# A change to a kernel

A Trainium2 kernel in Tile. Each change is traced through the code before it is run; then its result is given, and at the end why.

## The inputs

From the reference program:

~~~python
kernel_name = 'mk_adaln_d1_jaxref_r4_52f4b9'
_drawn_inputs = setup_inputs
def setup_inputs(seed: int=0):
    np.random.seed(seed)
    _w = jnp.asarray
    def _L0_attn_setup():
        import jax, jax.numpy as jnp
        import numpy as np
        EPS = 1e-15
        HEAD_DIM = 32
        PAD_VAL = 1.0
        key = jax.random.key(seed)
        k1, k2, k3, k4 = jax.random.split(key, 4)
        B, N, C = (2, 1024, 512)
        s = 1.0 / np.sqrt(C).astype(np.float32)
        x = jax.random.normal(k1, (B, N, C), jnp.float32)
        w_qkv = jax.random.normal(k2, (3 * C, C), jnp.float32) * s
        w_proj = jax.random.normal(k3, (C, C), jnp.float32) * s
        b_proj = jax.random.normal(k4, (C,), jnp.float32) * 0.01
        return {'x': x, 'w_qkv': w_qkv, 'w_proj': w_proj, 'b_proj': b_proj}
    _L0_attn_in = _L0_attn_setup()
    def _L0_ffn_setup():
        import jax, jax.numpy as jnp
        import numpy as np
        TOP_K = 2
        key = jax.random.key(seed)
        ks = jax.random.split(key, 4)
        G, S, F, E, H = (4, 512, 512, 8, 512)
        return {'x': jax.random.normal(ks[0], (G, S, F), dtype=jnp.float32), 'router_logits': jax.random.normal(ks[1], (F, E), dtype=jnp.float32) * 0.02, 'gating_einsum': jax.random.normal(ks[2], (E, 2, H, F), dtype=jnp.float32) * 0.02, 'linear': jax.random.normal(ks[3], (E, H, F), dtype=jnp.float32) * 0.02, 'per_expert_scale': jnp.ones((E,), dtype=jnp.float32), 'router_scale': jnp.ones((F,), dtype=jnp.float32)}
    _L0_ffn_in = _L0_ffn_setup()
    _L0_c = _w((lambda *s: np.random.randn(*s).astype(np.float32) * 0.05)(2, 512))
    _L0_wmod = _w((lambda *s: np.random.randn(*s).astype(np.float32) * 0.05)(512, 6 * 512) * 512 ** (-0.5))
    _d = {'L0_attn_x': _L0_attn_in['x'], 'L0_attn_w_qkv': _L0_attn_in['w_qkv'], 'L0_attn_w_proj': _L0_attn_in['w_proj'], 'L0_attn_b_proj': _L0_attn_in['b_proj'], 'L0_ffn_router_logits': _L0_ffn_in['router_logits'], 'L0_ffn_gating_einsum': _L0_ffn_in['gating_einsum'], 'L0_ffn_linear': _L0_ffn_in['linear'], 'L0_ffn_per_expert_scale': _L0_ffn_in['per_expert_scale'], 'L0_ffn_router_scale': _L0_ffn_in['router_scale'], 'L0_c': _L0_c, 'L0_wmod': _L0_wmod}
    _x0 = _d['L0_attn_x']
    _d['L0_attn_x'] = jax.random.normal(jax.random.fold_in(jax.random.key(seed), 1), (2, 4096, 512), dtype=_x0.dtype)
    del _x0
    return _d
def setup_inputs(seed=0):
    import zlib
    import numpy as np
    out = dict(_drawn_inputs(seed))
    spreads = {'L0_ffn_per_expert_scale': (1.0, 0.6), 'L0_ffn_router_scale': (1.0, 0.6)}
    factors = {'L0_attn_w_qkv': 8.0,
     'L0_attn_w_proj': 7.993,
     'L0_attn_b_proj': 8.0,
     'L0_ffn_router_logits': 6.807,
     'L0_ffn_gating_einsum': 5.853,
     'L0_ffn_linear': 5.858,
     'L0_c': 4.628,
     'L0_wmod': 4.646}
    for name, (base, spread) in spreads.items():
        noise = np.random.default_rng([zlib.crc32(name.encode()), seed]).standard_normal(out[name].shape)
        drawn = base * np.exp(spread * noise) if base else spread * noise
        out[name] = jnp.asarray(drawn.astype(out[name].dtype))
    for name, factor in factors.items():
        out[name] = (out[name] * factor).astype(out[name].dtype)
    return out
~~~

## The kernel

This version passes the check below. Parts that the changes do not touch are left out, as marked.

~~~python
from contextlib import ExitStack
import concourse.bass as bass
import concourse.tile as tile
from concourse import mybir
from concourse.bass import IndirectOffsetOnAxis
from concourse.masks import make_identity
from concourse._compat import with_exitstack
FP = mybir.dt.float32
I32 = mybir.dt.int32
AF = mybir.ActivationFunctionType
ALU = mybir.AluOpType
AX = mybir.AxisListType
PSUM = bass.MemoryType.PSUM
DRAM = bass.MemoryType.DRAM
P = 128
B, N, C = 2, 4096, 512
HEADS, HD = 16, 32
E, TOPK, H = 8, 2, 512
KC = C // P
HC = H // P
TB = 512
NT = TB // P
NTOK = B * N
NBLK = N // TB
GH = P // HD
# ... lines 26 to 31 stand in the diff
DEN_EPS = 1e-15
MASKED = -3.0e38
@with_exitstack
def adaln_linear_attention_moe_kernel(
    ctx: ExitStack,
    tc: tile.TileContext,
    x: bass.AP,
    wqkv: bass.AP,
    wproj: bass.AP,
# ... lines 41 to 47 stand in the diff
    wmod: bass.AP,
    out: bass.AP,
):
    nc = tc.nc
    const = ctx.enter_context(tc.tile_pool(name="const", bufs=1))
    dram = ctx.enter_context(tc.tile_pool(name="dram", bufs=1, space=DRAM))
    h2_d = dram.tile([NTOK + TB, C], FP, tag="h2d", name="h2_d")
    map_d = dram.tile([E * CAP + TB, 2], FP, tag="mapd", name="map_d")
    ident = const.tile([P, P], FP, tag="ident", name="ident")
    make_identity(nc, ident)
    ones = const.tile([P, P], FP, tag="ones", name="ones")
# ... lines 59 to 65 left out
    nc.gpsimd.affine_select(
        out=head_mask, in_=ones[:, 0:GH], compare_op=ALU.is_ge, fill=0.0, base=0,
        pattern=[[-HD, GH]], channel_multiplier=1,
    )
    nc.gpsimd.affine_select(
        out=head_mask, in_=head_mask, compare_op=ALU.is_ge, fill=0.0, base=HD - 1,
# ... lines 72 to 77 left out
    def iota(shape, pattern, mult, tag, pool=const):
        ti = pool.tile(shape, I32, tag=tag + "i", name=tag + "_i")
        nc.gpsimd.iota(ti, pattern=pattern, base=0, channel_multiplier=mult)
        tf = pool.tile(shape, FP, tag=tag, name=tag)
        nc.vector.tensor_copy(tf, ti)
        return tf
    iota_e = iota([P, E], [[1, E]], 0, "iota_e")
    iota_e8 = const.tile([P, E], FP, tag="iota_e8", name="iota_e8")
    nc.vector.tensor_scalar(iota_e8, iota_e, float(E), None, ALU.add)
    iota_tok = iota([P, TOPK, NT], [[0, TOPK], [1, NT]], NT, "iota_tok")
    scatters = []
# ... lines 89 to 94 stand in the diff
        sm = st.enter_context(tc.tile_pool(name="sm", bufs=2))
        ps_t = st.enter_context(tc.tile_pool(name="ps_t", bufs=2, space=PSUM))
        ps_m = st.enter_context(tc.tile_pool(name="ps_m", bufs=5, space=PSUM))
        ps_s = st.enter_context(tc.tile_pool(name="ps_s", bufs=1, space=PSUM))
        def big(name):
            return wk.tile([P, KC, TB], FP, tag="big", name=name, bufs=5)
        def row(tag, name, bufs):
            return wk.tile([P, C], FP, tag=tag, name=name, bufs=bufs)
        def bank(name):
            return ps_m.tile([P, 512], FP, tag="mm", name=name)
        cnd = wp.tile([P, KC, B], FP, tag="cnd", name="cnd")
        nc.sync.dma_start(out=cnd, in_=cond)
        xin = {}
        def load_x(b, i):
            r0 = b * N + i * TB
            xt = wk.tile([P, NT, C], FP, tag="x", name=f"x_{b}_{i}", bufs=2)
            nc.sync.dma_start(
                out=xt, in_=x[r0 : r0 + TB, :].rearrange("(p t) c -> p t c", t=NT)
            )
            xin[(b, i)] = xt
        def chunks(src):
            return src.rearrange("(k p) n -> p k n", p=P)
        load_x(0, 0)
        def load_mod(m):
            wm = big(f"wm_{m}")
# ... lines 120 to 123 left out
        for c0 in (C, 0):
            nc.sync.dma_start(
                out=wqk_sb[:, :, c0 : c0 + C], in_=chunks(wqkv[:, c0 : c0 + C])
# ... lines 127 to 136 left out
        nc.vector.tensor_scalar(rs, rs, float(C) ** -0.5, None, ALU.mult)
        for k in range(KC):
            nc.vector.tensor_scalar(rl[:, k, :], rl[:, k, :], rs[:, k : k + 1], None, ALU.mult)
        silu = wp.tile([P, KC, B], FP, tag="silu", name="silu")
        nc.scalar.activation(silu, cnd, AF.Silu)
        def mod_row(m):
            wm = wm_of.pop(m) if m in wm_of else load_mod(m)
            pm = bank(f"pm_{m}")
            for k in range(KC):
                nc.tensor.matmul(
                    pm[0:B, :], silu[:, k, :], wm[:, k, :],
                    start=(k == 0), stop=(k == KC - 1),
                )
            return pm[0:B, :]
        modc = wp.tile([P, 2, KC, B], FP, tag="modc", name="modc")
        for m in range(2):
            mrow_sb = wk.tile([B, C], FP, tag="modrow", name=f"modrow_{m}", bufs=3)
            nc.vector.tensor_scalar(mrow_sb, mod_row(m), float(m), None, ALU.add)
            pc = ps_t.tile([P, 512], FP, tag="tr", name=f"pmc_{m}")
            for k in range(KC):
                nc.tensor.transpose(
                    pc[:, k * B : (k + 1) * B],
                    mrow_sb[:, k * P : (k + 1) * P],
                    ident[0:B, 0:B],
                )
            nc.vector.tensor_copy(
                modc[:, m], pc[:, 0 : KC * B].rearrange("p (k b) -> p k b", k=KC)
            )
        rows_d = dram.tile([4, B * C], FP, tag="rowsd", name="rows_d")
        ga = wp.tile([P, B, C], FP, tag="ga", name="ga")
        sb = wp.tile([P, B, C], FP, tag="sb", name="sb")
        cb1 = wp.tile([P, B, C], FP, tag="cb1", name="cb1")
        bg = wp.tile([P, B, C], FP, tag="bg", name="bg")
        def clamp_gate(dst, src, name):
            mag = wk.tile([B, C], FP, tag="modrow", name=f"mag_{name}", bufs=3)
            nc.scalar.activation(mag, src, AF.Abs)
            nc.vector.tensor_scalar(mag, mag, 0.25, None, ALU.max)
            nc.vector.tensor_scalar(dst, src, 0.0, 2.0, ALU.is_ge, ALU.mult)
            nc.vector.scalar_tensor_tensor(dst, dst, -1.0, mag, ALU.add, ALU.mult)
        def modulation_rows():
            for m, dst in ((2, ga), (3, sb), (4, cb1), (5, gb)):
                pr = mod_row(m)
                r = wk.tile([B, C], FP, tag="modrow", name=f"modrow_{m}", bufs=3)
                if m in (2, 5):
                    clamp_gate(r, pr, m)
                else:
                    nc.vector.tensor_scalar(r, pr, float(m == 4), None, ALU.add)
                d = rows_d[m - 2 : m - 1, :]
                nc.sync.dma_start(out=d.rearrange("o (b c) -> (o b) c", b=B), in_=r)
                nc.sync.dma_start(
                    out=dst.rearrange("p b c -> p (b c)"), in_=d.partition_broadcast(P)
                )
            for b in range(B):
                nc.vector.tensor_tensor(bg[:, b], bproj_sb, ga[:, b], ALU.mult)
        def padding():
            padi = wk.tile([P, TB], I32, tag="xh", name="padi", bufs=8)
            nc.gpsimd.iota(padi, pattern=[[1, TB]], base=NTOK, channel_multiplier=0)
            padm = big("padm")[:, 0:2, :].rearrange("p a (j s) -> p (a j) s", s=2)
            nc.gpsimd.memset(padm, 0.0)
            nc.vector.tensor_copy(padm[:, :, 0], padi)
            nc.sync.dma_start(
                out=map_d[0 : P * TB, :].rearrange("(p j) s -> p (j s)", j=TB),
                in_=padm.rearrange("p j s -> p (j s)"),
            )
            nc.sync.dma_start(
                out=map_d[E * CAP : E * CAP + TB, :].rearrange("(o j) s -> o (j s)", o=1),
                in_=padm[0:1].rearrange("p j s -> p (j s)"),
            )
            zeros = big("zeros").rearrange("p t c -> p (t c)")
            nc.gpsimd.memset(zeros, 0.0)
            for dst in (h2_d, out):
                nc.sync.dma_start(
# ... lines 209 to 214 stand in the diff
            s6 = sm.tile([P, NT, nc.vector.BN_STATS_DIM], FP, tag="bn6", name=f"bn6_{name}")
            mv = sm.tile([P, NT, 2], FP, tag="mv", name=f"mv_{name}", bufs=4)
            for t in range(NT):
                nc.vector.bn_stats(s6[:, t, :], src[:, t, :])
                nc.vector.bn_aggr(mv[:, t, :], s6[:, t, :])
            nc.scalar.activation(mv[:, :, 1], mv[:, :, 1], AF.Sqrt, bias=eps_ln)
            nc.vector.reciprocal(mv[:, :, 1], mv[:, :, 1])
            return mv
        prepared = {}
        def prepare(b, i):
# ... lines 225 to 229 left out
            for t in range(NT):
                h = row("xh", f"xh_{b}_{i}_{t}", 8)
                nc.vector.tensor_scalar(
                    h, xt[:, t, :], mv[:, t, 0:1], mv[:, t, 1:2], ALU.subtract, ALU.mult
                )
                xh.append(h)
            hT = big(f"hT_{b}_{i}")
            for k in range(KC):
                pt = ps_t.tile([P, 512], FP, tag="tr", name=f"pt_{b}_{i}_{k}")
                for t in range(NT):
                    nc.tensor.transpose(
                        pt[:, t * P : (t + 1) * P], xh[t][:, k * P : (k + 1) * P], ident
                    )
                nc.scalar.activation(
                    hT[:, k, :], pt, AF.Identity,
                    bias=modc[:, 0, k, b : b + 1], scale=modc[:, 1, k, b : b + 1],
                )
            prepared[(b, i)] = (xh, hT)
        def first(b, i, acc, ksum):
            xh, hT = prepared.pop((b, i))
            ks = []
            def product(dst, t, c0):
                for k in range(KC):
                    nc.tensor.matmul(
                        dst, hT[:, k, t * P : (t + 1) * P], wqk_sb[:, k, c0 : c0 + C],
                        start=(k == 0), stop=(k == KC - 1),
                    )
            for t in range(NT):
                pk = bank(f"pk_{b}_{i}_{t}")
                product(pk, t, C)
                kt = row("k", f"k_{b}_{i}_{t}", 5)
                nc.scalar.activation(kt, pk, AF.Relu)
                ks.append(kt)
                if i == 0 and t == 0:
                    nc.vector.tensor_copy(ksum, kt)
                else:
                    nc.vector.tensor_tensor(ksum, ksum, kt, ALU.add)
                yield
            for t in range(NT):
                pq = bank(f"pq_{b}_{i}_{t}")
                product(pq, t, 0)
                qt = row("qo", f"q_{b}_{i}_{t}", 3)
                nc.scalar.activation(qt, pq, AF.Relu)
                r0 = (b * NBLK + i) * P
                nc.sync.dma_start(out=q_d[r0 : r0 + P, t * C : (t + 1) * C], in_=qt)
                yield
            for g in range(KC):
                pa = bank(f"pa_{b}_{i}_{g}")
# ... lines 278 to 284 left out
                else:
                    nc.vector.tensor_tensor(acc[:, g, :], pa, acc[:, g, :], ALU.add)
                yield
            xt = xin.pop((b, i))
            nc.vector.tensor_tensor(
                xt, xt, bg[:, b].unsqueeze(1).to_broadcast([P, NT, C]), ALU.add
            )
            r0 = b * N + i * TB
            nc.sync.dma_start(
                out=xb_d[r0 : r0 + TB, :].rearrange("(p t) c -> p t c", t=NT), in_=xt
            )
        def load_weights(src, name):
            w = big(name)
            nc.sync.dma_start(out=w, in_=chunks(src))
            return w
        def merge(b, acc, ksum):
            wv = load_weights(wqkv[:, 2 * C : 3 * C], f"wv_{b}")
            wo = load_weights(wproj, f"wo_{b}")
            pks = bank(f"pks_{b}")
            nc.tensor.matmul(pks, ones, ksum, start=True, stop=True)
            kall = wp.tile([P, C], FP, tag="kall", name=f"kall_{b}", bufs=2)
            nc.scalar.copy(kall, pks)
# ... lines 307 to 332 left out
            for g in range(KC):
                pg = bank(f"pgm_{b}_{g}")
# ... lines 335 to 340 left out
        def attend(b, i, kall, gm):
            r0 = b * N + i * TB
# ... lines 343 to 365 left out
            def turn(t):
                qt = qs.pop(t)
                pt = ps_t.tile([P, 512], FP, tag="tr", name=f"pqt_{b}_{i}_{t}")
                for g in range(KC):
                    nc.tensor.transpose(
                        pt[:, g * P : (g + 1) * P], qt[:, g * P : (g + 1) * P], ident
                    )
                qT = row("tT", f"qT_{b}_{i}_{t}", 4)
                nc.scalar.copy(qT, pt)
                qs[t] = qT
# ... lines 376 to 396 left out
        def second_norm(b, i):
            xt = xatt.pop((b, i))
            r0 = b * N + i * TB
# ... lines 400 to 413 left out
            def turn(t):
                pt = ps_t.tile([P, 512], FP, tag="tr", name=f"ph_{b}_{i}_{t}")
                for k in range(KC):
                    nc.tensor.transpose(
                        pt[:, k * P : (k + 1) * P], h2[:, t, k * P : (k + 1) * P], ident
                    )
                h2T = row("tT", f"h2T_{b}_{i}_{t}", 4)
                nc.scalar.copy(h2T, pt)
                turned[t] = h2T
# ... lines 423 to 443 left out
        def route(blk, plg, ssq):
# ... lines 445 to 457 left out
            nc.vector.tensor_reduce(m, d, AX.X, ALU.max)
            nc.vector.tensor_tensor(d, d, over_e(m), ALU.subtract)
# ... lines 460 to 462 left out
            nc.vector.tensor_reduce(s, pr, AX.X, ALU.add)
            nc.vector.reciprocal(s, s)
            nc.vector.tensor_tensor(pr, pr, over_e(s), ALU.mult)
# ... lines 466 to 469 left out
            nc.vector.tensor_scalar(eq, d, 0.0, None, ALU.is_ge)
            for k in range(TOPK):
                if k:
                    nc.vector.scalar_tensor_tensor(d, oh[:, 0], MASKED, d, ALU.mult, ALU.add)
                    m2 = tl([P, NT], "m2")
                    nc.vector.tensor_reduce(m2, d, AX.X, ALU.max)
                    nc.vector.tensor_tensor(eq, d, over_e(m2), ALU.is_equal)
                nc.vector.scalar_tensor_tensor(
                    cand, eq, -float(E), over_t(iota_e8), ALU.mult, ALU.add
                )
                nc.vector.tensor_reduce(idx[:, k], cand, AX.X, ALU.min)
                nc.vector.tensor_tensor(oh[:, k], over_t(iota_e), over_e(idx[:, k]), ALU.is_equal)
            both = tl([P, NT, E], "both")
            nc.vector.tensor_tensor(both, oh[:, 0], oh[:, 1], ALU.add)
            pre = tl([P, NT, E], "pre")
            nc.vector.tensor_copy(pre[:, 0], cum)
            for t in range(1, NT):
                nc.vector.tensor_tensor(pre[:, t], pre[:, t - 1], both[:, t - 1], ALU.add)
            nc.vector.tensor_tensor(cum, pre[:, NT - 1], both[:, NT - 1], ALU.add)
# ... lines 489 to 497 left out
            def chosen(src, tag):
                prod = sm.tile([P, TOPK, NT * E], FP, tag="prod", name=f"prod_{tag}_{blk}")
                nc.vector.tensor_tensor(
                    prod, src, oh.rearrange("p k t e -> p k (t e)"), ALU.mult
                )
                got = tl([P, TOPK, NT], tag)
                nc.vector.tensor_reduce(
                    got, prod.rearrange("p k (t e) -> p k t e", t=NT), AX.X, ALU.add
                )
                return got
            def over_k(a):
                return a.unsqueeze(1).to_broadcast([P, TOPK, NT * E])
            rank = chosen(over_k(prk[:, 0 : NT * E]), "rank")
            slot = sm.tile([P, TOPK, NT], I32, tag="slot", name=f"slot_{blk}", bufs=3)
            nc.vector.scalar_tensor_tensor(slot, idx, float(CAP), rank, ALU.mult, ALU.add)
            pk = chosen(over_k(pr.rearrange("p t e -> p (t e)")), "pk")
            ren = tl([P, NT], "ren")
            nc.vector.tensor_tensor(ren, pk[:, 0], pk[:, 1], ALU.add)
# ... lines 516 to 520 left out
            nc.vector.tensor_tensor(
                prod,
                oh.rearrange("p k t e -> p (k t) e"),
                pes_sb.unsqueeze(1).to_broadcast([P, TOPK * NT, E]),
                ALU.mult,
            )
            sc = tl([P, TOPK, NT], "sc")
            nc.vector.tensor_reduce(sc.rearrange("p k t -> p (k t)"), prod, AX.X, ALU.add)
            nc.vector.tensor_tensor(
                pk, pk, ren.unsqueeze(1).to_broadcast([P, TOPK, NT]), ALU.mult
            )
            pair = sm.tile([P, TOPK, NT, 2], FP, tag="pair", name=f"pair_{blk}", bufs=3)
            nc.vector.tensor_tensor(pair[:, :, :, 1], pk, sc, ALU.mult)
            nc.vector.tensor_scalar(
                pair[:, :, :, 0], iota_tok, float(blk * TB), None, ALU.add
            )
            for k in range(TOPK):
                for t in range(NT):
                    ins = nc.gpsimd.indirect_dma_start(
                        out=map_d,
                        out_offset=IndirectOffsetOnAxis(ap=slot[:, k, t : t + 1], axis=0),
                        in_=pair[:, k, t, :],
                        in_offset=None,
                    )
                    tc.declare_no_dep(ins.ins, group="slots", reason="disjoint slots")
                    tc.add_to_no_dep_group("slots", ins.ins)
                    scatters.append(ins.ins)
# ... lines 548 to 553 stand in the diff
                    sums[b] = (
                        wp.tile([P, KC, C], FP, tag="acc", name=f"acc_{b}"),
                        wp.tile([P, C], FP, tag="ksum", name=f"ksum_{b}"),
                    )
                steps = first(b, i, *sums[b])
                if n == 0:
                    for _ in range(2 * NT):
                        next(steps)
                        yield
                    modulation_rows()
                if n + 1 < len(order):
# ... lines 565 to 570 stand in the diff
            for n in range(len(order) + 1):
                going = []
                if n < len(order):
                    b, i = order[n]
                    if b not in merged:
                        merged[b] = merge(b, *sums.pop(b))
                    going.append(attend(b, i, *merged[b]))
                if n:
                    going.append(second_norm(*order[n - 1]))
                for _ in range(NT + 2):
                    for g in going:
                        next(g)
                    yield
        a, z = firsts(), seconds()
        per_block = 3 * NT
        for _ in range(NBLK * per_block):
            next(a)
        for _ in range((NBLK - 1) * (NT + 2)):
            next(z)
            for _ in range(2):
                next(a, None)
        for _ in a:
            pass
        for _ in z:
            pass
        ptot = ps_s.tile([P, 512], FP, tag="sm", name="ptot")
        nc.tensor.matmul(ptot[:, 0:E], ones, cum, start=True, stop=True)
        tot = const.tile([P, E], FP, tag="tot", name="tot")
        nc.vector.tensor_copy(tot, ptot[:, 0:E])
    mt = ctx.enter_context(tc.tile_pool(name="mt", bufs=1))
    gw = ctx.enter_context(tc.tile_pool(name="gw", bufs=2))
    ew = ctx.enter_context(tc.tile_pool(name="ew", bufs=2))
    pe_t = ctx.enter_context(tc.tile_pool(name="pe_t", bufs=2, space=PSUM))
    pe_g = ctx.enter_context(tc.tile_pool(name="pe_g", bufs=4, space=PSUM))
    pe_y = ctx.enter_context(tc.tile_pool(name="pe_y", bufs=2, space=PSUM))
    def meta(shape, tag, dt=FP):
        return mt.tile(shape, dt, tag=tag, name=tag)
    iota_p = iota([P, 1], [[0, 1]], 1, "iota_p", mt)
    tri = iota([P, E, E], [[1, E], [-1, E]], 0, "tri", mt)
    nc.vector.tensor_scalar(tri, tri, 0.0, None, ALU.is_ge)
    def units_of(count, width, name):
        most = CAP // width
        marks = iota([P, most], [[width, most]], 0, "marks" + name, mt)
        below = meta([P, E, most], "below" + name)
        nc.vector.tensor_tensor(
            below,
            marks.unsqueeze(1).to_broadcast([P, E, most]),
            count.unsqueeze(2).to_broadcast([P, E, most]),
            ALU.is_lt,
        )
        n = meta([P, E], "n" + name)
        nc.vector.tensor_reduce(n, below, AX.X, ALU.add)
        return n
    def sums_to(n, name):
        upto = meta([P, E, E], "upto" + name)
        nc.vector.tensor_tensor(upto, tri, n.unsqueeze(1).to_broadcast([P, E, E]), ALU.mult)
        ends = meta([P, E], "ends" + name)
        nc.vector.tensor_reduce(ends, upto, AX.X, ALU.add)
        return ends
    def places(ends, length, name):
        iota_j = iota([P, length], [[1, length]], 0, "iota_j" + name, mt)
        ends_j = ends.unsqueeze(1).to_broadcast([P, length, E])
        past = meta([P, length, E], "past" + name)
        nc.vector.tensor_tensor(
            past, ends_j, iota_j.unsqueeze(2).to_broadcast([P, length, E]), ALU.is_le
        )
        ej = meta([P, length], "ej" + name)
        nc.vector.tensor_reduce(ej, past, AX.X, ALU.add)
        before = meta([P, length, E], "before" + name)
        nc.vector.tensor_tensor(before, past, ends_j, ALU.mult)
        lj = meta([P, length], "lj" + name)
        nc.vector.tensor_reduce(lj, before, AX.X, ALU.max)
        nc.vector.tensor_tensor(lj, iota_j, lj, ALU.subtract)
        return ej, lj
    tot1 = meta([P, E], "tot1")
    nc.vector.tensor_scalar(tot1, tot, float(1 - TB), None, ALU.add)
    nbig = units_of(tot1, TB, "b")
    ends_b = sums_to(nbig, "b")
    ej_b, lj_b = places(ends_b, NBIG, "b")
    used = meta([P, E], "used")
    nc.vector.tensor_tensor(used, ends_b, nbig, ALU.subtract)
    nc.vector.tensor_scalar(used, used, float(NBIG), None, ALU.min)
    nc.vector.scalar_tensor_tensor(used, ends_b, float(NBIG), used, ALU.min, ALU.subtract)
    rest = meta([P, E], "rest")
    nc.vector.scalar_tensor_tensor(rest, used, float(-TB), tot, ALU.mult, ALU.add)
    nsmall = units_of(rest, P, "s")
    ends_s = sums_to(nsmall, "s")
    ej_s, lj_s = places(ends_s, NSMALL, "s")
    first = meta([P, NSMALL, E], "first")
    skip = meta([P, E], "skip")
    nc.vector.tensor_scalar(skip, used, float(TB // P), None, ALU.mult)
    nxt = meta([P, NSMALL, E], "nxt")
    nc.vector.tensor_tensor(
        nxt,
        ej_s.unsqueeze(2).to_broadcast([P, NSMALL, E]),
        iota_e.unsqueeze(1).to_broadcast([P, NSMALL, E]),
        ALU.is_equal,
    )
    nc.vector.tensor_tensor(
        first, nxt, skip.unsqueeze(1).to_broadcast([P, NSMALL, E]), ALU.mult
    )
    own = meta([P, NSMALL], "own")
    nc.vector.tensor_reduce(own, first, AX.X, ALU.add)
    there = meta([P, NSMALL], "there")
    nc.vector.tensor_scalar(there, ej_s, E - 0.5, None, ALU.is_lt)
    nc.vector.tensor_tensor(lj_s, lj_s, own, ALU.add)
    nc.vector.tensor_tensor(lj_s, lj_s, there, ALU.mult)
    def rows(ej, lj, length, width, name):
        at = meta([P, length], "at" + name)
        nc.vector.scalar_tensor_tensor(at, ej, float(CAP // width), lj, ALU.mult, ALU.add)
        mrow = meta([P, length], "mrow" + name, I32)
        nc.vector.tensor_scalar(mrow, at, float(P), iota_p, ALU.mult, ALU.add)
        nc.vector.tensor_scalar(at, ej, float(E - 1), None, ALU.min)
# ... lines 684 to 707 stand in the diff
        for put in scatters:
            tc.add_manual_dep(
                got.ins, put.name,
# ... lines 711 to 872 stand in the diff
        "wmod": a["L0_wmod"],
    }
    nc = bacc.Bacc("TRN2", target_bir_lowering=False, num_devices=1)
    arrays, args = {}, []
    for name, v in laid.items():
        v = np.ascontiguousarray(v)
        arrays[f"in_{name}"] = v
        args.append(
            nc.dram_tensor(f"in_{name}", v.shape, mybir.dt.from_np(v.dtype), kind="ExternalInput").ap()
        )
    args.append(nc.dram_tensor("out_0", (NTOK + TB, C), FP, kind="ExternalOutput").ap())
# ... lines 884 to 886 left out
    return np.asarray(r.results[0]["out_0"])[:NTOK].reshape(B, N, C)
~~~

## The check

Each version is built for the chip and then run in the instruction-level simulator with its race detector on. The run must end, and the outputs must be finite and agree with the reference within bounds. A version can fail by a data race, a semaphore race, a deadlock, NaN or inf, wrong values, a read of memory that it has not written, or a refusal by the build. The simulator fills memory that was never written with NaN and refuses most reads of bytes that still belong to an earlier tile. Tile gives a tile its slot at its first write; tiles of one tag take their slots in the order in which the code first writes them, while other ready work may be reordered; a deadlock over slots is found when the kernel is built.

## Change 1, to the kernel above

~~~diff
--- before.py
+++ after.py
@@ -26,6 +26,9 @@
 CAP = NTOK
 NBIG = (NTOK * TOPK - E * (TB - 1) + TB - 1) // TB
 NSMALL = (NTOK * TOPK) // P + E - 1 - NBIG * NT
+KH = KC // 2
+QN = TB // 2
+NRAW, NSUM = 3, 4
 NSURE = 29
 LN_EPS = 1e-5
 RMS_EPS = 1e-6
@@ -41,7 +44,9 @@
     bproj: bass.AP,
     rlog: bass.AP,
     wgate: bass.AP,
+    wgate3: bass.AP,
     wlin: bass.AP,
+    wlin3: bass.AP,
     pes: bass.AP,
     rscale: bass.AP,
     cond: bass.AP,
@@ -89,6 +94,8 @@
     cum = const.tile([P, E], FP, tag="cum", name="cum")
     nc.vector.memset(cum, 0.0)
     gb = const.tile([P, B, C], FP, tag="gb", name="gb")
+    wgsum_d = dram.tile([E * 2 * P, NSUM * KH * QN], FP, tag="wgsd", name="wgsum_d")
+    wlsum_d = dram.tile([E * P, NSUM * KH * QN], FP, tag="wlsd", name="wlsum_d")
     with ExitStack() as st:
         wp = st.enter_context(tc.tile_pool(name="w", bufs=1))
         wk = st.enter_context(tc.tile_pool(name="wk", bufs=2))
@@ -209,6 +216,35 @@
                     out=dst[NTOK : NTOK + TB, :].rearrange("(p t) c -> p (t c)", t=NT),
                     in_=zeros,
                 )
+        def weight_sums():
+            jobs = []
+            for e in range(E):
+                rows = slice(e * P, (e + 1) * P)
+                for m in range(2):
+                    src = wgate[rows, m * 4 * KH * QN : (m + 1) * 4 * KH * QN]
+                    r0 = (2 * e + m) * P
+                    jobs.append((src, wgsum_d[r0 : r0 + P, :], True))
+                jobs.append((wlin[rows, :], wlsum_d[rows, :], False))
+            for n, (src, dst, left) in enumerate(jobs):
+                raw = big(f"wraw_{n}")
+                nc.gpsimd.dma_start(out=raw.rearrange("p q n -> p (q n)"), in_=src)
+                new = big(f"wnew_{n}")
+                a, b, c, d = (raw[:, q, :] for q in range(4))
+                s = [new[:, q, :] for q in range(4)]
+                if left:
+                    steps = (
+                        (s[0], d, c, ALU.add), (s[1], s[0], a, ALU.subtract),
+                        (s[2], a, d, ALU.subtract), (s[3], b, s[1], ALU.subtract),
+                    )
+                else:
+                    steps = (
+                        (s[0], d, a, ALU.subtract), (s[1], c, s[0], ALU.subtract),
+                        (s[2], c, d, ALU.subtract), (s[3], b, s[1], ALU.subtract),
+                    )
+                for to, one, two, op in steps:
+                    nc.vector.tensor_tensor(to, one, two, op)
+                nc.gpsimd.dma_start(out=dst, in_=new.rearrange("p q n -> p (q n)"))
+                yield
         q_d = dram.tile([B * NBLK * P, NT * C], FP, tag="qd", name="q_d")
         xb_d = dram.tile([NTOK, C], FP, tag="xbd", name="xb_d")
         def layer_stats(src, name):
@@ -548,6 +584,7 @@
         order = [(b, i) for b in range(B) for i in range(NBLK)]
         sums = {}
         def firsts():
+            wsums = weight_sums()
             prepare(0, 0)
             for n, (b, i) in enumerate(order):
                 if i == 0:
@@ -565,6 +602,8 @@
                     prepare(*order[n + 1])
                 if n == 0:
                     padding()
+                for _ in range(2 if b == 0 else 1):
+                    next(wsums, None)
                 yield from steps
         merged = {}
         def seconds():
@@ -684,24 +723,34 @@
         wrow = meta([P, length], "wrow" + name, I32)
         nc.vector.tensor_scalar(wrow, at, float(P), iota_p, ALU.mult, ALU.add)
         return mrow, wrow
-    rows_of = {
-        NT: rows(ej_b, lj_b, NBIG, TB, "b"),
-        1: rows(ej_s, lj_s, NSMALL, P, "s"),
-    }
+    rows_b = rows(ej_b, lj_b, NBIG, TB, "b")
+    rows_s = rows(ej_s, lj_s, NSMALL, P, "s")
+    wrow2 = meta([P, 2, NBIG], "wrow2", I32)
+    for m in range(2):
+        nc.vector.tensor_scalar(
+            wrow2[:, m], ej_b, float(2 * P), float(m * P), ALU.mult, ALU.add
+        )
+    nc.vector.tensor_tensor(
+        wrow2.rearrange("p m j -> p (m j)"),
+        wrow2.rearrange("p m j -> p (m j)"),
+        iota_p.to_broadcast([P, 2 * NBIG]),
+        ALU.add,
+    )
     n_small = meta([1, 1], "n_small", I32)
     nc.vector.tensor_copy(n_small, ends_s[0:1, E - 1 : E])
+    gdiff = meta([P, C], "gdiff")
+    nc.vector.tensor_tensor(gdiff, gb[:, 1], gb[:, 0], ALU.subtract)
     def gather(dst, src, ids):
         return nc.gpsimd.indirect_dma_start(
             out=dst, out_offset=None, in_=src, in_offset=IndirectOffsetOnAxis(ap=ids, axis=0)
         )
-    state = {}
-    def fetch(u):
-        ns, j = u
+    def flat(t):
+        return t.rearrange("p a k n -> p (a k n)")
+    def fetch_rows(ns, j, mrow, bufs):
         key = f"{ns}_{j}"
-        mrow, wrow = rows_of[ns]
-        mp = ew.tile([P, NT, 2], FP, tag="mp", name=f"mp_{key}", bufs=6)
+        mp = ew.tile([P, ns, 2], FP, tag=f"mp{ns}", name=f"mp_{key}", bufs=4)
         got = gather(
-            mp[:, 0:ns].rearrange("p t s -> p (t s)"),
+            mp.rearrange("p t s -> p (t s)"),
             map_d.rearrange("(r t) s -> r (t s)", t=ns),
             mrow[:, j : j + 1],
         )
@@ -711,162 +760,278 @@
                 mybir.DependencyInfo(mybir.DependencyClass.Sync, mybir.DependencyReason.DATA),
                 reason="the map is whole",
             )
-        wg = gw.tile([P, KC, 2 * H], FP, tag="wg", name=f"wg_{key}", bufs=3)
-        gather(wg.rearrange("p k n -> p (k n)"), wgate, wrow[:, j : j + 1])
-        wl = gw.tile([P, HC, C], FP, tag="wl", name=f"wl_{key}", bufs=4)
-        gather(wl.rearrange("p k n -> p (k n)"), wlin, wrow[:, j : j + 1])
-        ids = ew.tile([P, NT], I32, tag="ids", name=f"ids_{key}", bufs=6)
-        nc.vector.tensor_copy(ids[:, 0:ns], mp[:, 0:ns, 0])
-        sel = ew.tile([P, B, NT], FP, tag="sel", name=f"sel_{key}", bufs=6)
-        nc.vector.tensor_scalar(sel[:, 0, 0:ns], mp[:, 0:ns, 0], float(N), None, ALU.is_lt)
-        nc.vector.tensor_scalar(sel[:, 1, 0:ns], mp[:, 0:ns, 0], float(N), None, ALU.is_ge)
+        ids = ew.tile([P, ns], I32, tag=f"ids{ns}", name=f"ids_{key}", bufs=4)
+        nc.vector.tensor_copy(ids, mp[:, :, 0])
+        sel = ew.tile([P, ns], FP, tag=f"sel{ns}", name=f"sel_{key}", bufs=4)
+        nc.vector.tensor_scalar(sel, mp[:, :, 0], float(N), None, ALU.is_ge)
         xg = []
         for t in range(ns):
-            r = ew.tile([P, C], FP, tag="xg", name=f"xg_{key}_{t}", bufs=14)
+            r = ew.tile([P, C], FP, tag=f"xg{ns}", name=f"xg_{key}_{t}", bufs=bufs)
             gather(r, h2_d, ids[:, t : t + 1])
             xg.append(r)
-        state[u] = (mp, ids, sel, xg, wg, wl)
+        return mp, ids, sel, xg
+    def put(mp, ids, sel, t, y, src):
+        g = ew.tile([P, C], FP, tag="gsel", name="gsel", bufs=3)
+        nc.vector.scalar_tensor_tensor(
+            g, gdiff, sel[:, t : t + 1], gb[:, 0], ALU.mult, ALU.add
+        )
+        nc.vector.scalar_tensor_tensor(y, src, mp[:, t, 1:2], g, ALU.mult, ALU.mult)
+        nc.gpsimd.indirect_dma_start(
+            out=out,
+            out_offset=IndirectOffsetOnAxis(ap=ids[:, t : t + 1], axis=0),
+            in_=y,
+            in_offset=None,
+            compute_op=ALU.add,
+        )
+    def seven(name, left, right):
+        def pbank(tag):
+            return pe_g.tile([P, 2, QN], FP, tag=tag, name=f"{tag}_{name}")
+        def add(bank, s, fresh):
+            rhs = right(s)
+            for c in range(2):
+                for k in range(KH):
+                    nc.tensor.matmul(
+                        bank[:, c, :], left(s, c, k), rhs[:, k, :],
+                        start=fresh and c == 0 and k == 0, stop=(k == KH - 1),
+                    )
+        def plus(tag, one, two, bufs):
+            r = ew.tile([P, 2, QN], FP, tag=tag, name=f"{tag}_{name}", bufs=bufs)
+            nc.vector.tensor_tensor(r, one, two, ALU.add)
+            return r
+        px = pbank("X")
+        add(px, 1, True)
+        m1 = ew.tile([P, 2, QN], FP, tag="part", name=f"m1_{name}", bufs=4)
+        nc.scalar.copy(m1, px)
+        py = pbank("Y")
+        add(py, 6, True)
+        u2 = plus("part", m1, py, 4)
+        pz = pbank("Z")
+        add(pz, 5, True)
+        v = plus("part", m1, pz, 4)
+        add(px, 2, False)
+        add(py, 7, False)
+        c11 = plus("quar", v, py, 4)
+        add(pz, 3, False)
+        c01 = plus("quar", u2, pz, 4)
+        add(py, 4, False)
+        c10 = plus("quar", m1, py, 4)
+        return px, c01, c10, c11
+    xsum = {}
     acts = {}
-    def copy_out(n, dst, src):
-        if n % 2:
-            nc.scalar.copy(dst, src)
-        else:
-            nc.vector.tensor_copy(dst, src)
-    def gate_big(u, between):
-        _, j = u
-        _, _, _, xg, wg, _ = state[u]
-        xT = ew.tile([P, KC, TB], FP, tag="xT", name=f"xT_{j}", bufs=2)
+    head = {}
+    gate_w = {}
+    lin_w = {}
+    def fetch_gate(j, m):
+        w = gw.tile([P, NRAW + NSUM, KH, QN], FP, tag="wg", name=f"wg_{j}_{m}", bufs=3)
+        at = wrow2[:, m, j : j + 1]
+        gather(flat(w[:, 0:NRAW]), wgate3, at)
+        gather(flat(w[:, NRAW:]), wgsum_d, at)
+        gate_w[j, m] = w
+    def fetch_lin(j):
+        w = gw.tile([P, NRAW + NSUM, KH, QN], FP, tag="wl", name=f"wl_{j}", bufs=1)
+        at = rows_b[1][:, j : j + 1]
+        gather(flat(w[:, 0:NRAW]), wlin3, at)
+        gather(flat(w[:, NRAW:]), wlsum_d, at)
+        lin_w[j] = w
+    def fetch_big(j):
+        head[j] = fetch_rows(NT, j, rows_b[0], 5)
+        for m in range(2):
+            fetch_gate(j, m)
+    def turn_big(j):
+        xg = head[j][3]
+        xT = ew.tile([P, KC, TB], FP, tag="xT", name=f"xT_{j}", bufs=1)
         for k in range(KC):
             pt = pe_t.tile([P, TB], FP, tag="tr", name=f"px_{j}_{k}")
             for t in range(NT):
                 nc.tensor.transpose(
                     pt[:, t * P : (t + 1) * P], xg[t][:, k * P : (k + 1) * P], ident
                 )
-            copy_out(k, xT[:, k, :], pt)
-        aT = ew.tile([P, HC, TB], FP, tag="aT", name=f"aT_{j}", bufs=2)
-        for hc in range(HC):
-            pg = []
-            for half in range(2):
-                p = pe_g.tile([P, TB], FP, tag="g", name=f"pg_{j}_{hc}_{half}")
-                c0 = half * H + hc * P
-                for k in range(KC):
-                    nc.tensor.matmul(
-                        p, wg[:, k, c0 : c0 + P], xT[:, k, :],
-                        start=(k == 0), stop=(k == KC - 1),
-                    )
-                pg.append(p)
-            ge = ew.tile([P, TB], FP, tag="ge", name=f"ge_{j}_{hc}")
-            nc.scalar.activation(ge, pg[0], AF.Gelu_apprx_tanh)
-            nc.vector.tensor_tensor(aT[:, hc, :], pg[1], ge, ALU.mult)
-            if hc == 0:
-                between()
-        acts[u] = aT
-    def gate_small(u, between):
-        _, j = u
-        _, _, _, xg, wg, _ = state[u]
+            nc.scalar.copy(xT[:, k, :], pt)
+        x00, x01 = xT[:, 0:KH, 0:QN], xT[:, 0:KH, QN:]
+        x10, x11 = xT[:, KH:, 0:QN], xT[:, KH:, QN:]
+        xs = ew.tile([P, 3, KH, QN], FP, tag="xS", name=f"xS_{j}", bufs=1)
+        nc.vector.tensor_tensor(xs[:, 1], x11, x01, ALU.subtract)
+        nc.vector.tensor_tensor(x01, x01, x00, ALU.subtract)
+        nc.vector.tensor_tensor(xs[:, 0], x11, x01, ALU.subtract)
+        nc.vector.tensor_tensor(xs[:, 2], x10, xs[:, 0], ALU.subtract)
+        xsum[j] = {1: x00, 2: x10, 3: x11, 4: xs[:, 2], 5: x01, 6: xs[:, 0], 7: xs[:, 1]}
+    LEFT = {1: 0, 2: 1, 4: 2, 5: 3, 6: 4, 7: 5, 3: 6}
+    RIGHT = {1: 0, 2: 1, 3: 2, 5: 3, 6: 4, 7: 5, 4: 6}
+    def gate_big(j, m):
+        if m == 0:
+            acts[j] = ew.tile([P, HC, TB], FP, tag="aT", name=f"aT_{j}", bufs=1)
+        aT, w, xs = acts[j], gate_w.pop((j, m)), xsum[j]
+        g0, g1, v0, v1 = seven(
+            f"g{j}_{m}",
+            lambda s, c, k: w[:, LEFT[s], k, c * P : (c + 1) * P],
+            lambda s: xs[s],
+        )
+        for half, g, v in ((0, g0, v0), (1, g1, v1)):
+            ge = ew.tile([P, 2, QN], FP, tag="ge", name=f"ge_{j}_{m}_{half}", bufs=3)
+            nc.scalar.activation(ge, g, AF.Gelu_apprx_tanh)
+            nc.vector.tensor_tensor(
+                aT[:, 2 * m : 2 * m + 2, half * QN : (half + 1) * QN], v, ge, ALU.mult
+            )
+        if m == 1:
+            xsum.pop(j)
+            a00, a01 = aT[:, 0:KH, 0:QN], aT[:, KH:, 0:QN]
+            a10, a11 = aT[:, 0:KH, QN:], aT[:, KH:, QN:]
+            sums = ew.tile([P, 3, KH, QN], FP, tag="aS", name=f"aS_{j}", bufs=1)
+            nc.vector.tensor_tensor(sums[:, 1], a00, a10, ALU.subtract)
+            nc.vector.tensor_tensor(a10, a10, a11, ALU.add)
+            nc.vector.tensor_tensor(sums[:, 0], a10, a00, ALU.subtract)
+            nc.vector.tensor_tensor(sums[:, 2], a01, sums[:, 0], ALU.subtract)
+            acts[j] = {
+                1: a00, 2: a01, 4: a11, 5: a10, 6: sums[:, 0], 7: sums[:, 1], 3: sums[:, 2]
+            }
+    def linear_big(j):
+        mp, ids, sel, _ = head.pop(j)
+        a, w = acts.pop(j), lin_w.pop(j)
+        c00, c01, c10, c11 = seven(
+            f"l{j}",
+            lambda s, c, k: a[s][:, k, c * P : (c + 1) * P],
+            lambda s: w[:, RIGHT[s]],
+        )
+        for t in range(NT):
+            y = ew.tile([P, 2, QN], FP, tag="y", name=f"y_{j}_{t}", bufs=6)
+            g = ew.tile([P, 2, QN], FP, tag="gsel", name=f"gsel_{j}_{t}", bufs=3)
+            nc.vector.scalar_tensor_tensor(
+                g.rearrange("p h n -> p (h n)"), gdiff, sel[:, t : t + 1], gb[:, 0],
+                ALU.mult, ALU.add,
+            )
+            for half, src in enumerate((c00, c01) if t < 2 else (c10, c11)):
+                nc.vector.scalar_tensor_tensor(
+                    y[:, half], src[:, t % 2, :], mp[:, t, 1:2], g[:, half], ALU.mult, ALU.mult
+                )
+            nc.gpsimd.indirect_dma_start(
+                out=out,
+                out_offset=IndirectOffsetOnAxis(ap=ids[:, t : t + 1], axis=0),
+                in_=y.rearrange("p h n -> p (h n)"),
+                in_offset=None,
+                compute_op=ALU.add,
+            )
+    small = {}
+    def fetch_small(j):
+        wg = gw.tile([P, 2, 4, KH, QN], FP, tag="wgs", name=f"wgs_{j}", bufs=1)
+        gather(wg.rearrange("p m q k n -> p (m q k n)"), wgate, rows_s[1][:, j : j + 1])
+        small[j] = [*fetch_rows(1, j, rows_s[0], 2), wg]
+    def turn_in(j):
+        xg = small[j][3][0]
         xT = ew.tile([P, KC, P], FP, tag="xTs", name=f"xTs_{j}", bufs=2)
         pt = pe_t.tile([P, TB], FP, tag="tr", name=f"pxs_{j}")
         for k in range(KC):
             nc.tensor.transpose(
-                pt[:, k * P : (k + 1) * P], xg[0][:, k * P : (k + 1) * P], ident
-            )
-        copy_out(0, xT.rearrange("p k n -> p (k n)"), pt)
+                pt[:, k * P : (k + 1) * P], xg[:, k * P : (k + 1) * P], ident
+            )
+        nc.scalar.copy(xT.rearrange("p k n -> p (k n)"), pt)
+        small[j].append(xT)
+    def gate_small(j):
+        xT, wg = small[j].pop(), small[j].pop()
+        wl = gw.tile([P, 4, KH, QN], FP, tag="wls", name=f"wls_{j}", bufs=1)
+        gather(flat(wl), wlin, rows_s[1][:, j : j + 1])
         pg = []
-        for half in range(2):
-            p = pe_g.tile([P, H], FP, tag="g", name=f"pgs_{j}_{half}")
+        for half, quarters in enumerate(((0, 1), (3, 2))):
+            p = pe_g.tile([P, 2, QN], FP, tag="XY"[half], name=f"pgs_{j}_{half}")
             for k in range(KC):
                 nc.tensor.matmul(
-                    p, xT[:, k, :], wg[:, k, half * H : (half + 1) * H],
+                    p, xT[:, k, :], wg[:, :, quarters[k // KH], k % KH, :],
                     start=(k == 0), stop=(k == KC - 1),
                 )
-            pg.append(p)
-            if half == 0:
-                between()
-        ge = ew.tile([P, H], FP, tag="ge", name=f"ges_{j}")
+            pg.append(p.rearrange("p m n -> p (m n)"))
+        ge = ew.tile([P, H], FP, tag="ge", name=f"ges_{j}", bufs=3)
         nc.scalar.activation(ge, pg[0], AF.Gelu_apprx_tanh)
         ar = ew.tile([P, H], FP, tag="ar", name=f"ar_{j}")
         nc.vector.tensor_tensor(ar, pg[1], ge, ALU.mult)
-        acts[u] = ar
-    def turn(u):
-        _, j = u
-        ar = acts[u]
+        small[j] += [wl, ar]
+    def turn_out(j):
+        ar = small[j].pop()
         pt = pe_t.tile([P, TB], FP, tag="tr", name=f"pas_{j}")
         for hc in range(HC):
             nc.tensor.transpose(pt[:, hc * P : (hc + 1) * P], ar[:, hc * P : (hc + 1) * P], ident)
         aT = ew.tile([P, HC, P], FP, tag="aTs", name=f"aTs_{j}", bufs=2)
-        copy_out(1, aT.rearrange("p k n -> p (k n)"), pt)
-        acts[u] = aT
-    def linear_out(u):
-        ns, j = u
-        mp, ids, sel, _, _, wl = state.pop(u)
-        aT = acts.pop(u)
-        for t in range(ns):
-            py = pe_y.tile([P, C], FP, tag="y", name=f"py_{ns}_{j}_{t}")
-            for hc in range(HC):
-                nc.tensor.matmul(
-                    py, aT[:, hc, t * P : (t + 1) * P], wl[:, hc, :],
-                    start=(hc == 0), stop=(hc == HC - 1),
-                )
-            g = ew.tile([P, C], FP, tag="gsel", name=f"gsel_{ns}_{j}_{t}")
-            nc.scalar.activation(g, gb[:, 0], AF.Copy, scale=sel[:, 0, t : t + 1])
-            nc.vector.scalar_tensor_tensor(
-                g, gb[:, 1], sel[:, 1, t : t + 1], g, ALU.mult, ALU.add
-            )
-            y = ew.tile([P, C], FP, tag="y", name=f"y_{ns}_{j}_{t}", bufs=5)
-            nc.vector.scalar_tensor_tensor(y, py, mp[:, t, 1:2], g, ALU.mult, ALU.mult)
-            nc.gpsimd.indirect_dma_start(
-                out=out,
-                out_offset=IndirectOffsetOnAxis(ap=ids[:, t : t + 1], axis=0),
-                in_=y,
-                in_offset=None,
-                compute_op=ALU.add,
-            )
-    def run(units):
-        for u in units[0:2]:
-            fetch(u)
-        for n in range(len(units) + 1):
-            last = units[n - 1] if n else None
-            def between():
-                if last and last[0] == 1:
-                    turn(last)
-            if n < len(units):
-                if n + 2 < len(units):
-                    fetch(units[n + 2])
-                u = units[n]
-                (gate_small if u[0] == 1 else gate_big)(u, between)
-            else:
-                between()
-            if last:
-                linear_out(last)
-    units = []
-    for j in range(max(NBIG, NSURE)):
-        if j < NBIG:
-            units.append((NT, j))
-        if j < NSURE:
-            units.append((1, j))
-    run(units)
+        nc.scalar.copy(aT.rearrange("p k n -> p (k n)"), pt)
+        small[j].append(aT)
+    def linear_small(j):
+        mp, ids, sel, _, wl, aT = small.pop(j)
+        p = pe_g.tile([P, 2, QN], FP, tag="Z", name=f"py_{j}")
+        for hc in range(HC):
+            q = (slice(0, 4, 3), slice(1, 3))[hc // KH]
+            nc.tensor.matmul(
+                p, aT[:, hc, :], wl[:, q, hc % KH, :], start=(hc == 0), stop=(hc == HC - 1)
+            )
+        y = ew.tile([P, C], FP, tag="y", name=f"ys_{j}", bufs=6)
+        put(mp, ids, sel, 0, y, p.rearrange("p h n -> p (h n)"))
+    def smalls(count):
+        fetch_small(0)
+        for j in range(count + 1):
+            if j:
+                turn_out(j - 1)
+            if j < count:
+                turn_in(j)
+            yield
+            if j:
+                linear_small(j - 1)
+            if j < count:
+                gate_small(j)
+                if j + 1 < count:
+                    fetch_small(j + 1)
+            yield
+    fetch_big(0)
+    turns = smalls(NSURE)
+    twice = NBIG // (NSURE + 1 - NBIG)
+    turn_big(0)
+    for j in range(NBIG):
+        fetch_lin(j)
+        if j + 1 < NBIG:
+            fetch_big(j + 1)
+        gate_big(j, 0)
+        next(turns)
+        gate_big(j, 1)
+        next(turns)
+        if j + 1 < NBIG:
+            turn_big(j + 1)
+        more = j % twice == twice - 1
+        if more:
+            next(turns, None)
+        linear_big(j)
+        if more:
+            next(turns, None)
+    for _ in turns:
+        pass
     left = nc.values_load(n_small, min_val=0, max_val=NSMALL)
+    def rare(j0, j1):
+        for j in range(j0, j1):
+            fetch_small(j)
+            turn_in(j)
+            gate_small(j)
+            turn_out(j)
+            linear_small(j)
     half = (NSURE + NSMALL + 1) // 2
     with tc.If(left > NSURE):
-        run([(1, j) for j in range(NSURE, half)])
+        rare(NSURE, half)
         with tc.If(left > half):
-            run([(1, j) for j in range(half, NSMALL)])
+            rare(half, NSMALL)
 def kernel(**inputs):
     import numpy as np
     import concourse.bacc as bacc
     from concourse.bass_utils import run_bass_kernel_spmd
     a = {n: np.asarray(v) for n, v in inputs.items()}
     by_chunk = lambda w, n: w.reshape(n, P, -1).transpose(1, 0, 2)
-    gate_w = a["L0_ffn_gating_einsum"].transpose(0, 3, 1, 2).reshape(E, KC, P, 2 * H)
-    lin_w = a["L0_ffn_linear"].reshape(E, HC, P, C)
+    gate_w = a["L0_ffn_gating_einsum"].transpose(0, 3, 1, 2)
+    gate_w = gate_w.reshape(E, 2, KH, P, 2, 2, QN).transpose(0, 3, 5, 4, 1, 2, 6)
+    gate_w = gate_w.reshape(E, P, 2, 4, KH * QN)[:, :, :, [0, 1, 3, 2]]
+    lin_w = a["L0_ffn_linear"].reshape(E, 2, KH, P, 2, QN).transpose(0, 3, 1, 4, 2, 5)
+    lin_w = lin_w.reshape(E, P, 4, KH * QN)[:, :, [0, 2, 3, 1]]
     laid = {
         "x": a["L0_attn_x"].reshape(NTOK, C),
         "wqkv": a["L0_attn_w_qkv"].T,
         "wproj": a["L0_attn_w_proj"].T,
         "bproj": a["L0_attn_b_proj"].reshape(1, C),
         "rlog": by_chunk(a["L0_ffn_router_logits"], KC),
-        "wgate": gate_w.transpose(0, 2, 1, 3).reshape(E * P, KC * 2 * H),
-        "wlin": lin_w.transpose(0, 2, 1, 3).reshape(E * P, HC * C),
+        "wgate": gate_w.reshape(E * P, -1),
+        "wgate3": gate_w[:, :, :, 0:3].transpose(0, 2, 1, 3, 4).reshape(E * 2 * P, -1),
+        "wlin": lin_w.reshape(E * P, -1),
+        "wlin3": lin_w[:, :, 0:3].reshape(E * P, -1),
         "pes": a["L0_ffn_per_expert_scale"].reshape(1, E),
         "rscale": a["L0_ffn_router_scale"].reshape(KC, P).T,
         "cond": by_chunk(a["L0_c"].T, KC),
~~~

### Trace

1. Hunks in order.
 a. Constants `KH = 2`, `QN = 256`, `NRAW, NSUM = 3, 4`.
 b. New arguments `wgate3`, `wlin3`.
 c. DRAM tiles `wgsum_d`, `wlsum_d`.
 d. Generator `weight_sums`, using two tiles of tag `big` per job.
 e. `firsts` starts it and steps it 2 or 1 times a block.
 f. `rows_b`, `rows_s`, `wrow2`, `gdiff` replace `rows_of`.
 g. `fetch_rows`, with tags `mp4/mp1`, `ids`, `sel`, `xg`.
 h. `put` and `seven`: PSUM tags `X`, `Y`, `Z` from `pe_g`; SBUF tags `part`, `quar`.
 i. Big-unit path: `wg`, `wl`, `xT`, `xS`, `aT`, `aS`.
 j. Small-unit path: `wgs`, `wls`; PSUM tags `tr`, `X`, `Y`, `Z`.
 k. A new schedule, and the rare branches.
 l. Host layout of the weights in quarters.

2. `weight_sums` count. The jobs are 8 experts × (2 gate + 1 linear) = 24. The call is `for _ in range(2 if b == 0 else 1): next(wsums, None)`. Eight blocks with b = 0 give 16 and eight with b = 1 give 8, so 24. Every row of `wgsum_d` (16·128) and `wlsum_d` (8·128) is written before the later gathers. Each job reads 4·2·256 = 2048 columns into `raw`, which is [128, 4, 512], also 2048. Closed.

3. Is the seven-product algebra right? Left job: quarters are stored a, b, c, d = A11, A12, A22, A21 (host order [0, 1, 3, 2]). Then s0 = A21+A22, s1 = s0−A11, s2 = A11−A21, s3 = A12−s1. `LEFT` gives 1→A11, 2→A12, 4→A22, 5→s0, 6→s1, 7→s2, 3→s3. On the right, `turn_big` gives x01 := B12−B11, xs0 = B22−(B12−B11), xs1 = B22−B12 taken before the overwrite, and xs2 = B21−xs0. In `seven`, X ends as M1+M2; c01 = M1+M6+M5+M3; c10 = M1+M6+M7+M4; c11 = M1+M5+M6+M7. This is the Winograd form with the sign of M4 taken into xs2. Closed.

4. The linear product. Host order [0, 2, 3, 1] stores B11, B21, B22, B12 as a, b, c, d. The right job gives s0 = B12−B11, s1 = B22−s0, s2 = B22−B12, s3 = B21−s1. `RIGHT` maps 1, 2, 3 to the raw B11, B21, B22 and 5, 6, 7, 4 to the sums. For the left, aT after `gate_big(j, 1)` gives a00−a10, then a10+a11, minus a00, and a01 minus that: S3, S1, S2, S4. Agrees.

5. Do accumulation bits hold up in `add`? `start=fresh and c == 0 and k == 0` clears the 2 KiB bank once. A tile [128, 2, 256] in fp32 is 2048 bytes, exactly one bank. The c = 1, k = 0 matmul finds clear bits in columns 256 to 511 and overwrites; later products with `fresh=False` find them set and add. The Trainium skill's PSUM page states that a start clears the whole bank's bits in the written quadrants, that a matmul without it adds or overwrites by the bit, and that a synchronised read mid-group is allowed. On a chip, by these bits, the values close.

6. How many banks do these tiles need? `return pe_g.tile([P, 2, QN], FP, tag=tag, name=f"{tag}_{name}")` passes no `bufs`, so the pool's count applies. The pool lines lie outside every hunk: `pe_t ... bufs=2`, `pe_g ... bufs=4`, `pe_y ... bufs=2`. Could an unprinted edit have altered them? Hunk offsets settle this: the hunk at -565 +602 enters with an offset of 37 and adds two lines, making 39; the next is -684 +723, again 39. The pool lines between the two are thus unaltered.

7. Sum of banks. Tiles of one tag share `bufs` slots, and different tags have their own. Tag `tr` takes 2 banks. Tags `X`, `Y`, `Z` take 4 each, 12. `pe_y` no longer has a tile, so count it as 0. Total 14 banks. PSUM has 8 banks of 2 KiB per partition, as the skill's PSUM page says. Even `pe_g` alone is 24 KiB against 16 KiB.

8. Was the old count within the limit? Previously `tr` 2 + `g` 4 + `y` 2 = 8, a full PSUM with one tag per pool. The earlier pools `ps_t`, `ps_m`, `ps_s` (2+5+1 = 8) belong to `st`, which closes before these open, so they neither add to nor relieve the sum. Could two tags share slots? The names are three distinct strings in `pbank`, and the small path reuses them by `tag="XY"[half]` and `tag="Z"`, adding no more. The three slot sets do not fit; there is no space for them at build time.

9. SBUF in the last phase. `gw`: 3·14336 + 14336 + 16384 + 8192 = 81920 bytes. `ew`: xg 14336, gsel 6144, part and quar 16384, xT 8192, xS 6144, aT 8192, aS 6144, ge 6144, y 12288, xTs + ar + aTs 12288, total 96256 plus small tags. Together about 174 KiB, with `mt` and `const` on the order of tens of KiB in a 208 KiB limit. Not clearly over, and not needed for the finding.

10. Remaining places. NBIG = 12807 // 512 = 25, NSMALL = 128 + 7 − 100 = 35. `twice = 25 // 5 = 5`, so `turns` is advanced 50 + 10 = 60 times, against 2·30 = 60 yields: no exhausted `next`. `wrow2` is 256·e + 128·m + p, matching `r0 = (2 * e + m) * P`. `put` and `linear_big` accumulate into `out` through the same kind of DMA as before. Nothing here comes earlier than the build.

11. Weighing. Algebra, indices and generator counts hold. The certain fault is PSUM space: three four-slot tags plus two transposition banks ask for 14 banks of 8. It is independent of schedule and is met before any instruction runs, so the forecast is a refusal by the build for lack of PSUM space.

Verdict before the run: the build refuses it (chance of passing: 4 in 100).

### Result

The version was refused by the build.

~~~text
ValueError: Not enough space for pool "pe_g" with 24 kb per partition, max_allocated=0 in MemoryType.PSUM. There was 6 banks left
  Pool allocated at kernel.py:643
  line 1050, in kernel: adaln_linear_attention_moe_kernel(tc, *args)
~~~

## Why change 1 failed

Another version passed the same check. Against the failing version (the hunks that bear on the fault; one other is left out):

~~~diff
--- before.py
+++ after.py
@@ -640,8 +640,7 @@
     gw = ctx.enter_context(tc.tile_pool(name="gw", bufs=2))
     ew = ctx.enter_context(tc.tile_pool(name="ew", bufs=2))
     pe_t = ctx.enter_context(tc.tile_pool(name="pe_t", bufs=2, space=PSUM))
-    pe_g = ctx.enter_context(tc.tile_pool(name="pe_g", bufs=4, space=PSUM))
-    pe_y = ctx.enter_context(tc.tile_pool(name="pe_y", bufs=2, space=PSUM))
+    pe_g = ctx.enter_context(tc.tile_pool(name="pe_g", bufs=6, space=PSUM))
     def meta(shape, tag, dt=FP):
         return mt.tile(shape, dt, tag=tag, name=tag)
     iota_p = iota([P, 1], [[0, 1]], 1, "iota_p", mt)
@@ -784,38 +783,32 @@
             compute_op=ALU.add,
         )
     def seven(name, left, right):
-        def pbank(tag):
-            return pe_g.tile([P, 2, QN], FP, tag=tag, name=f"{tag}_{name}")
-        def add(bank, s, fresh):
+        def product(s):
+            bank = pe_g.tile([P, 2, QN], FP, tag="g", name=f"p{s}_{name}")
             rhs = right(s)
             for c in range(2):
                 for k in range(KH):
                     nc.tensor.matmul(
                         bank[:, c, :], left(s, c, k), rhs[:, k, :],
-                        start=fresh and c == 0 and k == 0, stop=(k == KH - 1),
-                    )
-        def plus(tag, one, two, bufs):
-            r = ew.tile([P, 2, QN], FP, tag=tag, name=f"{tag}_{name}", bufs=bufs)
+                        start=(k == 0), stop=(k == KH - 1),
+                    )
+            return bank
+        def plus(tag, one, two):
+            r = ew.tile([P, 2, QN], FP, tag=tag, name=f"{tag}_{name}", bufs=5)
             nc.vector.tensor_tensor(r, one, two, ALU.add)
             return r
-        px = pbank("X")
-        add(px, 1, True)
-        m1 = ew.tile([P, 2, QN], FP, tag="part", name=f"m1_{name}", bufs=4)
-        nc.scalar.copy(m1, px)
-        py = pbank("Y")
-        add(py, 6, True)
-        u2 = plus("part", m1, py, 4)
-        pz = pbank("Z")
-        add(pz, 5, True)
-        v = plus("part", m1, pz, 4)
-        add(px, 2, False)
-        add(py, 7, False)
-        c11 = plus("quar", v, py, 4)
-        add(pz, 3, False)
-        c01 = plus("quar", u2, pz, 4)
-        add(py, 4, False)
-        c10 = plus("quar", m1, py, 4)
-        return px, c01, c10, c11
+        p1 = product(1)
+        m1 = ew.tile([P, 2, QN], FP, tag="part", name=f"m1_{name}", bufs=5)
+        nc.scalar.copy(m1, p1)
+        u2 = plus("part", m1, product(6))
+        p5 = product(5)
+        u4 = plus("part", u2, p5)
+        u3 = plus("part", u2, product(7))
+        c11 = plus("quar", u3, p5)
+        c00 = plus("quar", m1, product(2))
+        c01 = plus("quar", u4, product(3))
+        c10 = plus("quar", u3, product(4))
+        return c00, c01, c10, c11
     xsum = {}
     acts = {}
     head = {}
@@ -931,7 +924,7 @@
         gather(flat(wl), wlin, rows_s[1][:, j : j + 1])
         pg = []
         for half, quarters in enumerate(((0, 1), (3, 2))):
-            p = pe_g.tile([P, 2, QN], FP, tag="XY"[half], name=f"pgs_{j}_{half}")
+            p = pe_g.tile([P, 2, QN], FP, tag="g", name=f"pgs_{j}_{half}")
             for k in range(KC):
                 nc.tensor.matmul(
                     p, xT[:, k, :], wg[:, :, quarters[k // KH], k % KH, :],
@@ -953,7 +946,7 @@
         small[j].append(aT)
     def linear_small(j):
         mp, ids, sel, _, wl, aT = small.pop(j)
-        p = pe_g.tile([P, 2, QN], FP, tag="Z", name=f"py_{j}")
+        p = pe_g.tile([P, 2, QN], FP, tag="g", name=f"py_{j}")
         for hc in range(HC):
             q = (slice(0, 4, 3), slice(1, 3))[hc // KH]
             nc.tensor.matmul(
~~~

A PSUM pool holds its buffer count for each tag. The change leaves `pe_g` at `bufs=4`, where it had the single tag `g` (4 banks), and now allocates three tags from it: `X`, `Y` and `Z`, through `pbank` and through the small path's `tag="XY"[half]` and `tag="Z"`. None of these calls passes its own `bufs`. Each tile is `[P, 2, QN]` in fp32: 2·256·4 = 2048 bytes, one bank. So the pool asks for 3·4·2 KiB = 24 KiB per partition, 12 banks, which is the message's "24 kb". `pe_t` already holds 2 of the 8 banks for `tr`, leaving the 6 that the message reports.

The deciding rule comes from the code's pools (same tag shares `bufs` slots, each tag has its own) with the 8 banks of 2 KiB per partition on the Trainium skill's PSUM page; the message confirms the 24 KiB asked for and the 6 banks left.

The repair puts every product under one tag `g`, gives `pe_g` `bufs=6` and drops the unused `pe_y`: 2 + 6 = 8 banks. To do so it rewrites `seven` so that each product has its own bank and sums are formed in SBUF. That cures the shortage.

On a chip. The build refuses this version, so no program exists and nothing reaches a chip.

The trace in hindsight. Steps 6 and 7 decided it: the pool lines lie outside every hunk, so `pe_g` keeps `bufs=4`, and three tags at four slots gave 12 banks, with 2 for `tr` making 14 against 8. The message confirms 24 KiB and 6 banks left. One inference in step 6 is too strong: equal hunk offsets show only that no lines were added or removed on balance, since a line replaced one for one leaves the offset as it was. Its conclusion is true all the same, as the repair's diff prints the `pe_g` line of the failing version with `bufs=4`.

The SBUF doubt in step 9 rested partly on a guess about `mt` and `const`. The passing version keeps the same large tags, with `part` and `quar` raised from 4 to 5 slots each, and builds. The in-bank accumulation of step 5 is not run: the passing version gives each product its own bank.

To carry over. When a change splits one PSUM tag into several within an unchanged pool, multiply the pool's `bufs` by the number of tags without their own count, add the slots of tags with their own count, take each slot at the banks of its tile, and add the other open pools, against 8 banks.
